# A change to a kernel

A Trainium2 kernel in Tile for eight cores. Each change is traced through the code before it is run; then its result is given, and at the end why.

## The inputs

From the reference program:

~~~python
kernel_name = 'mk_vit_tower_d1_tok_img1024_r4_126472'
~~~

The reference program's inputs, by name, type and shape, before any split over the cores:

~~~text
x: bfloat16 [16, 4, 128, 256]
L0_tok_w1: bfloat16 [32, 128]
L0_tok_b1: bfloat16 [32]
L0_tok_w2: bfloat16 [512, 32]
L0_tok_b2: bfloat16 [512]
L0_attn_Wq: bfloat16 [256, 256]
L0_attn_Wk: bfloat16 [256, 256]
L0_attn_Wv: bfloat16 [256, 256]
L0_attn_Wo: bfloat16 [256, 256]
L0_attn_rel_emb: bfloat16 [32, 16]
L0_ffn_Wg: bfloat16 [256, 8]
L0_ffn_bg: bfloat16 [8]
L0_ffn_W1: bfloat16 [8, 256, 1024]
L0_ffn_b1: bfloat16 [8, 1024]
L0_ffn_W2: bfloat16 [8, 1024, 256]
L0_ffn_b2: bfloat16 [8, 256]
~~~

## The kernel

This version passes the check below.

~~~python
import numpy as np
import ml_dtypes
import concourse.bass as bass
import concourse.tile as tile
from concourse import mybir
from concourse.libnrt import PhysicalAddress
from concourse.replica_groups import get_dma_mask_from_physical, logical_to_physical_core_id
BF = mybir.dt.bfloat16
F32 = mybir.dt.float32
ALU = mybir.AluOpType
ACT = mybir.ActivationFunctionType
AX = mybir.AxisListType
NB, G, C, D = 2, 4, 128, 256
NE, HID = 8, 1024
NA = 2
NS = 512
EPS_LN = 1e-5
EPS_MOE = 1e-12
LO, HI = 1e-25, 1e25
def input_shard_spec():
    return {"x": (("core_a", "core_b", "hbm"), None, None, None)}
def _buckets():
    rel = np.arange(-127, 128)
    nb = 16
    out = (rel > 0).astype(np.int32) * nb
    a = np.abs(rel)
    rp = np.maximum(a, 1).astype(np.float32)
    large = 8 + (np.log(rp / np.float32(8)) / np.float32(np.log(128 / 8)) * np.float32(8)).astype(np.float32)
    large = np.minimum(np.floor(large + np.float32(1e-5)).astype(np.int32), nb - 1)
    return out + np.where(a < 8, a, large)
def _consts_a():
    ident = np.eye(128)
    oh = np.zeros((128, 256))
    oh[_buckets(), np.arange(255)] = 1.0
    return np.concatenate([ident, oh], 1).astype(ml_dtypes.bfloat16)
def _consts_b():
    p = np.arange(128)
    anti = np.eye(128)[::-1]
    tri = (p[:, None] < p[None, :]).astype(np.float64)
    iota = np.broadcast_to(np.arange(512)[None, :] - 256, (128, 512)).astype(np.float64)
    iota8 = np.broadcast_to(np.arange(8)[None, :], (128, 8)).astype(np.float64)
    ones = np.ones((128, 128))
    krow = np.where(p % 32 == 16, -1.0, 0.0)[:, None] * np.ones((1, 2))
    return np.concatenate([anti, tri, iota, ones, krow, iota8], 1).astype(ml_dtypes.bfloat16)
def kernel(tc, ins, outs):
    nc = tc.nc
    out = outs[0]
    cda = nc.inline_tensor(_consts_a(), name="kconsts_a")
    cdb = nc.inline_tensor(_consts_b(), name="kconsts_b")
    import contextlib
    with contextlib.ExitStack() as es:
        sb = es.enter_context(tc.sbuf_pool(name="sb", bufs=1))
        wk = es.enter_context(tc.sbuf_pool(name="wk", bufs=2))
        pacc = es.enter_context(tc.psum_pool(name="pacc", bufs=1))
        pp = es.enter_context(tc.psum_pool(name="pp", bufs=2))
        def ps(shape, dt=F32):
            return pp.tile(shape, dt, name="ps", tag="ps", bufs=2)
        def pq(shape, dt=F32):
            return pp.tile(shape, dt, name="pq", tag="pq", bufs=4)
        def warm(n):
            junk = pq([128, 512])
            for _ in range(n):
                nc.tensor.matmul(junk[:], lhsT=ident, rhs=xs[:, 0, 0:2, :].rearrange("p g d -> p (g d)"), start=True, stop=True, skip_group_check=True)
        xs = sb.tile([128, NB, G, D], BF, name="xs")
        csta = sb.tile([128, 384], BF, name="csta")
        cstb = sb.tile([128, 906], BF, name="cstb")
        w1r = sb.tile([32, 128], BF, name="w1r")
        w2r = sb.tile([128, 128], BF, name="w2r")
        b1c = sb.tile([32, 1], BF, name="b1c")
        b2g = sb.tile([128, 4], BF, name="b2g")
        rel = sb.tile([32, 16], BF, name="rel")
        wr = [sb.tile([128, 2, 256], BF, name=f"wr{i}") for i in range(4)]
        Hk = sb.tile([128, 16, 128], BF, name="Hk")
        W1 = [sb.tile([128, 2, HID], BF, name=f"W1_{e}") for e in range(NE)]
        W2 = [sb.tile([128, 8, D], BF, name=f"W2_{e}") for e in range(NE)]
        wg = sb.tile([128, 2, NE], BF, name="wg")
        bgb = sb.tile([128, NE], BF, name="bgb")
        fb1 = sb.tile([128, HID], BF, name="fb1")
        nc.vector.memset(fb1[:], 0.0)
        fb2 = sb.tile([8, D], BF, name="fb2")
        x = ins["x"]
        nc.sync.dma_start(out=csta[:], in_=cda[:, :])
        nc.gpsimd.dma_start(out=rel[:], in_=ins["L0_attn_rel_emb"][:, :])
        nc.scalar.dma_start(out=w1r[:], in_=ins["L0_tok_w1"][:, :])
        nc.sync.dma_start(out=xs[:].rearrange("c b g d -> c (b g) d"), in_=x[:, :, :, :].rearrange("b g c d -> c (b g) d"))
        nc.gpsimd.dma_start(out=w2r[:], in_=ins["L0_tok_w2"][:, :].rearrange("(c g) h -> c (g h)", g=4))
        nc.gpsimd.dma_start(out=b1c[:], in_=ins["L0_tok_b1"][:].unsqueeze(1))
        nc.gpsimd.dma_start(out=b2g[:], in_=ins["L0_tok_b2"][:].rearrange("(c g) -> c g", g=4))
        for i, n in enumerate(["Wq", "Wk", "Wv", "Wo"]):
            nc.sync.dma_start(out=wr[i][:], in_=ins["L0_attn_" + n][:, :].rearrange("(c p) d -> p c d", p=128))
        nc.sync.dma_start(out=cstb[:], in_=cdb[:, :])
        nc.sync.dma_start(out=wg[:], in_=ins["L0_ffn_Wg"][:, :].rearrange("(k p) e -> p k e", p=128))
        nc.sync.dma_start(out=bgb[:], in_=ins["L0_ffn_bg"][:].partition_broadcast(128))
        nc.sync.dma_start(out=fb1[0:8, :], in_=ins["L0_ffn_b1"][:, :])
        nc.sync.dma_start(out=fb2[:], in_=ins["L0_ffn_b2"][:, :])
        for e in range(NE):
            nc.sync.dma_start(out=W1[e][:], in_=ins["L0_ffn_W1"][e, :, :].rearrange("(k p) h -> p k h", p=128))
            nc.sync.dma_start(out=W2[e][:], in_=ins["L0_ffn_W2"][e, :, :].rearrange("(c p) d -> p c d", p=128))
        ident = csta[:, 0:128]
        oneh = csta[:, 128:384]
        anti = cstb[:, 0:128]
        tri = cstb[:, 128:256]
        iota = cstb[:, 256:768]
        onesb = cstb[:, 768:896]
        krow = cstb[:, 896:897]
        iota8 = cstb[:, 898:906]
        qkpad = [sb.tile([128, 2, 16, 32], BF, name=f"qkpad{i}") for i in range(2)]
        nc.gpsimd.memset(qkpad[0][:], 0.0)
        nc.gpsimd.memset(qkpad[1][:], 0.0)
        vaug = sb.tile([128, NB, 16, 17], BF, name="vaug")
        nc.gpsimd.memset(vaug[:], 1.0)
        mpad = [sb.tile([128, 4, 128], BF, name=f"mpad{b}") for b in range(NB)]
        for b in range(NB):
            nc.gpsimd.memset(mpad[b][:], 0.0)
        onef = sb.tile([128, 1], F32, name="onef")
        nc.vector.memset(onef[:], 1.0)
        ind8 = sb.tile([128, NE, 256], BF, name="ind8")
        nc.gpsimd.tensor_copy(ind8[:], ident[:, 0:8].unsqueeze(2).to_broadcast([128, NE, 256]))
        mhalf = sb.tile([128, 1], F32, name="mhalf")
        nc.vector.memset(mhalf[:], -0.5)
        ETY = mybir.EngineType
        es.enter_context(tc.manual_schedule(engines={ETY.PE, ETY.Activation, ETY.DVE, ETY.Pool}))
        hbs = [None] * 4
        tpws = [None] * 4
        def hankel(i, lo=0, hi=32):
            if lo == 0:
                hbs[i] = pq([128, 32, 16])
            for kk in range(lo, hi):
                k0 = 32 * i + kk
                nc.tensor.matmul(hbs[i][:, kk, :], lhsT=oneh[0:32, k0:k0 + 128], rhs=rel[:], start=(kk == 0), stop=True, skip_group_check=True)
        def hk_evac(i):
            nc.scalar.copy(Hk[:, :, 32 * i:32 * i + 32], hbs[i][:].rearrange("p k h -> p h k"))
        w1t = sb.tile([128, 32], BF, name="w1t")
        w2t = sb.tile([32, 4, 128], BF, name="w2t")
        wT = [qkpad[0], qkpad[1], sb.tile([128, 2, 256], BF, name="wTv"), sb.tile([128, 2, 256], BF, name="wTo")]
        def weight_t(i):
            tpw = (pq if i < 2 else ps)([128, 2, 256], BF)
            for dk in range(2):
                for ec in range(2):
                    nc.tensor.transpose(tpw[:, dk, ec * 128:(ec + 1) * 128], wr[i][:, ec, dk * 128:(dk + 1) * 128], ident)
            tpws[i] = tpw
        def wt_evac(i):
            tpw = tpws[i]
            if i < 2:
                dst = qkpad[i][:, :, :, 0:16]
                src = tpw[:].rearrange("p k (h c) -> p k h c", c=16)
                if i == 0:
                    nc.scalar.mul(dst, src, 0.25)
                else:
                    nc.scalar.copy(dst, src)
            else:
                nc.scalar.copy(wT[i][:], tpw[:])
        tp = ps([128, 32], BF)
        nc.tensor.transpose(tp[:], w1r[:], ident[:32, :32])
        nc.vector.tensor_copy(w1t[:], tp[:])
        hankel(0)
        hk_evac(0)
        hankel(1)
        hk_evac(1)
        aps = ps([128, NB, 32])
        for b in range(NB):
            for g in range(G):
                for dj in range(2):
                    nc.tensor.matmul(aps[:, b, :], lhsT=xs[:, b, g, dj * 128:(dj + 1) * 128], rhs=w1t[:],
                                     start=(g == 0 and dj == 0), stop=(g == G - 1 and dj == 1))
        asb = sb.tile([128, NB, 32], F32, name="asb")
        nc.vector.tensor_copy(asb[:], aps[:])
        weight_t(0)
        wt_evac(0)
        hps = ps([32, NB])
        for b in range(NB):
            nc.tensor.matmul(hps[:, b:b + 1], lhsT=asb[:, b, :], rhs=onef[:], start=True, stop=True)
        tp = ps([32, 4, 128], BF)
        for g in range(4):
            nc.tensor.transpose(tp[:, g, :], w2r[:, g * 32:(g + 1) * 32], ident)
        weight_t(1)
        hankel(2, 0, 8)
        pre = sb.tile([32, NB], F32, name="pre")
        nc.vector.tensor_scalar(pre[:], hps[:], 1.0 / D, b1c[:], ALU.mult, ALU.add)
        sq = sb.tile([32, NB], F32, name="sq")
        nc.vector.scalar_tensor_tensor(sq[:], pre[:], 0.044715, pre[:], ALU.mult, ALU.mult)
        nc.vector.scalar_tensor_tensor(sq[:], sq[:], 1.0, pre[:], ALU.add, ALU.mult)
        nc.vector.tensor_scalar(w2t[:], tp[:], 0.5, 0.0, ALU.mult, ALU.add)
        th = sb.tile([32, NB], F32, name="th")
        nc.scalar.activation(th[:], sq[:], ACT.Tanh, scale=0.7978845608028654)
        wt_evac(1)
        hh = sb.tile([32, NB], BF, name="hh")
        nc.vector.scalar_tensor_tensor(hh[:], th[:], 1.0, pre[:], ALU.add, ALU.mult)
        lps = ps([128, NB, G])
        for g in range(G):
            nc.tensor.matmul(lps[:, :, g], lhsT=w2t[:, g, :], rhs=hh[:], start=True, stop=True)
        hankel(2, 8, 32)
        lg = sb.tile([128, NB, G], F32, name="lg")
        nc.vector.tensor_tensor(lg[:], lps[:], b2g[:].unsqueeze(1).to_broadcast([128, NB, G]), ALU.add)
        mx = sb.tile([128, NB], F32, name="mx")
        nc.vector.tensor_reduce(mx[:], lg[:], AX.X, ALU.max, negate=True)
        ex = sb.tile([128, NB, G], F32, name="ex")
        sm = sb.tile([128, NB], F32, name="sm")
        for b in range(NB):
            nc.scalar.activation(ex[:, b, :], lg[:, b, :], ACT.Exp, bias=mx[:, b:b + 1], accum_out=sm[:, b:b + 1])
        rsm = sb.tile([128, NB], F32, name="rsm")
        hk_evac(2)
        hankel(3)
        hk_evac(3)
        diag = sb.tile([128, NB, G, 128], BF, name="diag")
        acc = [pacc.tile([128, D], F32, name=f"acc{b}")[:] for b in range(NB)]
        wts = sb.tile([128, NB, G], F32, name="wts")
        def gate(b, g, two):
            if two:
                nc.vector.tensor_scalar(diag[:, b, g, :], ident, ex[:, b, g:g + 1], rsm[:, b:b + 1], ALU.mult, ALU.mult)
            else:
                nc.vector.tensor_scalar(diag[:, b, g, :], ident, wts[:, b, g:g + 1], 0.0, ALU.mult, ALU.add)
            nc.tensor.matmul(acc[b], lhsT=diag[:, b, g, :], rhs=xs[:, b, g, :], start=(g == 0), stop=False,
                             skip_group_check=True)
        def gate_w(b):
            nc.vector.tensor_scalar(wts[:, b, :], ex[:, b, :], rsm[:, b:b + 1], 0.0, ALU.mult, ALU.add)
        sts, mvs, rss = {}, {}, {}
        def bn(b, n):
            st = sts.get((b, n)) or sb.tile([128, 6], F32, name=f"st{n}{b}")
            nc.vector.bn_stats(st[:], acc[b])
            sts[b, n] = st
        def aggregate(b, n):
            mv = mvs.get((b, n)) or sb.tile([128, 2], F32, name=f"mv{n}{b}")
            nc.vector.bn_aggr(mv[:], sts[b, n][:])
            mvs[b, n] = mv
        def rstd(b, n):
            rs = rss.get((b, n)) or sb.tile([128, 1], F32, name=f"rs{n}{b}")
            nc.vector.tensor_scalar(rs[:], mvs[b, n][:, 1:2], EPS_LN, 0.0, ALU.add, ALU.add)
            nc.gpsimd.tensor_tensor(rs[:], rs[:], mhalf[:], ALU.pow)
            rss[b, n] = rs
        nc.vector.reciprocal(rsm[:, 0:1], sm[:, 0:1])
        gate(0, 0, True)
        gate_w(0)
        gate(0, 1, True)
        nc.vector.reciprocal(rsm[:, 1:2], sm[:, 1:2])
        gate(0, 2, False)
        gate_w(1)
        gate(0, 3, False)
        for g in range(G):
            gate(1, g, False)
        bn(0, 1)
        aggregate(0, 1)
        rstd(0, 1)
        bn(1, 1)
        aggregate(1, 1)
        weight_t(2)
        weight_t(3)
        wt_evac(2)
        wt_evac(3)
        def normalize(b, n, dst):
            nc.vector.tensor_scalar(dst, acc[b], mvs[b, n][:, 0:1], rss[b, n][:], ALU.subtract, ALU.mult)
        hn2 = sb.tile([128, NB, D], BF, name="hn2")
        h2T = sb.tile([128, 2, NB, 128], BF, name="h2T")
        def both(shape, name, dt=BF):
            return [sb.tile(shape, dt, name=f"{name}{b}") for b in range(NB)]
        hn = both([128, D], "hn")
        hnT = both([128, 2, 128], "hnT")
        Qs = both([128, 4, 128], "Qs")
        Ks = both([128, 4, 128], "Ks")
        P = both([128, 4, 4, 128], "P")
        rcs = sb.tile([128, NB, 16], F32, name="rcs")
        rc = [rcs[:, b, :] for b in range(NB)]
        rcc = sb.tile([128, NB, 16], F32, name="rcc")
        okr = sb.tile([128, NB, 16], BF, name="okr")
        oks = sb.tile([1, 1], F32, name="oks")
        bad = sb.tile([1, 1], mybir.dt.int32, name="bad")
        ctx = both([128, 16, 16], "ctx")
        ctxT = both([128, 2, 128], "ctxT")
        def transpose_h(b, tpx):
            for k in range(2):
                nc.tensor.transpose(tpx[:, k, :], hn[b][:, k * 128:(k + 1) * 128], ident)
            (nc.scalar.copy if b else nc.vector.tensor_copy)(hnT[b][:], tpx[:])
        def project(b, w, dst, copy):
            pj = ps([128, 4, 128])
            for j in range(4):
                for k in range(2):
                    nc.tensor.matmul(pj[:, j, :], lhsT=w[:, k, 4 * j:4 * j + 4, :].rearrange("p h c -> p (h c)"),
                                     rhs=hnT[b][:, k, :], start=(k == 0), stop=(k == 1))
            copy(dst[b][:], pj[:])
        def values(b, vps):
            for k in range(2):
                nc.tensor.matmul(vps[:, b, :, :].rearrange("p h c -> p (h c)"), lhsT=hnT[b][:, k, :], rhs=wT[2][:, k, :], start=(k == 0), stop=(k == 1))
            nc.vector.tensor_copy(vaug[:, b, :, 0:16], vps[:, b, :, :])
        Ms = [sb.tile([128, 4, 128], BF, name=f"Ms{b}") for b in range(NB)]
        def safe_scores(b):
            nc.scalar.activation(Ks[b][:], Ks[b][:], ACT.Identity, bias=krow)
            for i in range(4):
                S = ps([128, 4, 128])
                nc.tensor.matmul(S[:], lhsT=anti, rhs=Hk[:, i:16:4, :], start=True, stop=False, skip_group_check=True)
                r = slice(32 * i, 32 * i + 32)
                for j in range(4):
                    nc.tensor.matmul(S[:, j, :], lhsT=Qs[b][r, j, :], rhs=Ks[b][r, j, :], start=False, stop=True, skip_group_check=True)
                nc.vector.tensor_reduce(mpad[b][:, :, 32 * i + 16], S[:], AX.X, ALU.max)
            mps = ps([128, 4, 128])
            nc.tensor.matmul(mps[:], lhsT=ident, rhs=Qs[b][:], start=True, stop=False, skip_group_check=True)
            for j in range(4):
                nc.tensor.matmul(mps[:, j, :], lhsT=mpad[b][:, j, :], rhs=ident, start=False, stop=True, skip_group_check=True)
            nc.scalar.copy(Ms[b][:], mps[:])
            for i in range(4):
                T = ps([128, 4, 128])
                r = slice(32 * i, 32 * i + 32)
                for j in range(4):
                    nc.tensor.matmul(T[:, j, :], lhsT=Hk[:, 4 * j + i, :], rhs=anti, start=(j == 0), stop=False, skip_group_check=True)
                for j in range(4):
                    nc.tensor.matmul(T[:, j, :], lhsT=Ks[b][r, j, :], rhs=Ms[b][r, j, :], start=False, stop=True, skip_group_check=True)
                nc.scalar.activation(P[b][:, i, :, :], T[:], ACT.Exp)
        def probs_a(i, pool):
            T = pool([128, 4, 128])
            for j in range(4):
                nc.tensor.matmul(T[:, j, :], lhsT=Hk[:, 4 * j + i, :], rhs=anti, start=(j == 0), stop=False, skip_group_check=True)
            return T
        def probs_b(b, half, T):
            for j in range(4):
                for n in range(2):
                    i = 2 * half + n
                    r = slice(32 * i, 32 * i + 32)
                    nc.tensor.matmul(T[n][:, j, :], lhsT=Ks[b][r, j, :], rhs=Qs[b][r, j, :], start=False, stop=True, skip_group_check=True)
            for n in range(2):
                nc.scalar.activation(P[b][:, 2 * half + n, :, :], T[n][:], ACT.Exp)
        cxs = [None] * NB
        def check_sums():
            nc.vector.tensor_scalar(rcc[:], rcs[:], LO, HI, ALU.max, ALU.min)
            nc.vector.tensor_tensor(okr[:], rcc[:], rcs[:], ALU.is_equal)
        def count_sums():
            okp = pq([1, NB * 16])
            nc.tensor.matmul(okp[:], lhsT=onesb[:, 0:1], rhs=okr[:].rearrange("p b h -> p (b h)"), start=True, stop=True)
            return okp
        def flag_sums(okp):
            nc.vector.tensor_reduce(oks[:], okp[:], AX.X, ALU.add)
            nc.vector.tensor_scalar(bad[:], oks[:], 128.0 * NB * 16 - 0.5, 0.0, ALU.is_lt, ALU.add)
        def context(b, pool=pq):
            cx = pool([128, 16, 17])
            for i in range(4):
                for j in range(4):
                    h = 4 * j + i
                    nc.tensor.matmul(cx[:, h, :], lhsT=P[b][:, i, j, :], rhs=vaug[:, b, h, :], start=(i == 0 and j == 0), stop=True, skip_group_check=True)
            cxs[b] = cx
        def context_n(b):
            cx = cxs[b]
            nc.vector.reciprocal(rc[b], cx[:, :, 16])
            nc.vector.tensor_tensor(ctx[b][:], cx[:, :, 0:16], rc[b].unsqueeze(2).to_broadcast([128, 16, 16]), ALU.mult)
        def context_t(b, pool=pq):
            ctxf = ctx[b][:].rearrange("p h c -> p (h c)")
            tpc = pool([128, 2, 128], BF)
            for k in range(2):
                nc.tensor.transpose(tpc[:, k, :], ctxf[:, k * 128:(k + 1) * 128], ident)
            nc.scalar.copy(ctxT[b][:], tpc[:])
        def project_out(b):
            for k in range(2):
                nc.tensor.matmul(acc[b], lhsT=ctxT[b][:, k, :], rhs=wT[3][:, k, :], start=False, stop=False, skip_group_check=True)
        hc = both([128, D], "hc")
        def transpose_h2(b):
            src = hc[b][:]
            tpx = ps([128, 2, 128], BF)
            for k in range(2):
                nc.tensor.transpose(tpx[:, k, :], src[:, k * 128:(k + 1) * 128], ident)
            (nc.vector.tensor_copy if b else nc.scalar.copy)(h2T[:, :, b, :], tpx[:])
        normalize(0, 1, hn[0][:])
        rstd(1, 1)
        tpx1 = pq([128, 2, 128], BF)
        A = [probs_a(0, pq), probs_a(1, pq)]
        transpose_h(0, ps([128, 2, 128], BF))
        normalize(1, 1, hn[1][:])
        project(0, wT[1], Ks, nc.scalar.copy)
        project(0, wT[0], Qs, nc.vector.tensor_copy)
        transpose_h(1, tpx1)
        B = [probs_a(2, pq)]
        project(1, wT[1], Ks, nc.vector.tensor_copy)
        probs_b(0, 0, A)
        project(1, wT[0], Qs, nc.vector.tensor_copy)
        B.append(probs_a(3, pq))
        probs_b(0, 1, B)
        A = [probs_a(0, pq), probs_a(1, pq)]
        probs_b(1, 0, A)
        vps = pq([128, NB, 16, 16])
        values(0, vps)
        A = [probs_a(2, ps), probs_a(3, ps)]
        probs_b(1, 1, A)
        values(1, vps)
        context(0)
        context_n(0)
        warm(1)
        context(1)
        warm(1)
        context_t(0)
        context_n(1)
        warm(1)
        check_sums()
        context_t(1)
        project_out(0)
        bn(0, 2)
        warm(1)
        project_out(1)
        okp = count_sums()
        aggregate(0, 2)
        bn(1, 2)
        nm0 = sb.tile([128, 1], F32, name="nm0")
        def center(b):
            if b == 0:
                nc.vector.tensor_scalar(nm0[:], mvs[0, 2][:, 0:1], -1.0, 0.0, ALU.mult, ALU.add)
                nc.scalar.activation(hc[0][:], acc[0], ACT.Identity, bias=nm0[:])
            else:
                nc.vector.tensor_scalar(hc[1][:], acc[1], mvs[1, 2][:, 0:1], 0.0, ALU.subtract, ALU.add)
        center(0)
        rstd(0, 2)
        aggregate(1, 2)
        center(1)
        rstd(1, 2)
        flag_sums(okp)
        b1t = sb.tile([128, NE, 4], F32, name="b1t")
        tpb = pq([128, 4, NE])
        for c in range(4):
            nc.tensor.matmul(tpb[:, c, :], lhsT=fb1[:, c * 128:(c + 1) * 128], rhs=ident[:, 0:NE], start=True, stop=True)
        warm(3)
        transpose_h2(0)
        gl = sb.tile([128, NB, NE], F32, name="gl")
        top = sb.tile([128, NB, 8], F32, name="top")
        idx = sb.tile([128, NB, 8], mybir.dt.uint32, name="idx")
        eq = sb.tile([128, NB, 2, NE], BF, name="eq")
        lt = sb.tile([128, NB, 2, NE], BF, name="lt")
        i8 = iota8.unsqueeze(1).to_broadcast([128, 2, NE])
        gpss = [None] * NB
        def router(b):
            gpss[b] = ps([128, NE])
            for k in range(2):
                nc.tensor.matmul(gpss[b][:], lhsT=h2T[:, k, b, :], rhs=wg[:, k, :], start=(k == 0), stop=(k == 1))
        def logits(b):
            nc.vector.scalar_tensor_tensor(gl[:, b, :], gpss[b][:], rss[b, 2][:], bgb[:], ALU.mult, ALU.add)
        def top8(b):
            nc.vector.max(top[:, b, :], gl[:, b, :])
        def top_idx(b):
            nc.vector.max_index(idx[:, b, :], top[:, b, :], gl[:, b, :])
        def choices(b, dst, op):
            ib = idx[:, b, 0:2].unsqueeze(2).to_broadcast([128, 2, NE])
            nc.vector.tensor_tensor(dst[:, b, :, :], i8, ib, op)
        rps = {}
        def ranks():
            pps = pq([128, NB, NE])
            cps = pq([1, 2, NE])
            for b in range(NB):
                for r in range(2):
                    nc.tensor.matmul(pps[:], lhsT=onesb, rhs=lt[:, b, r, :].unsqueeze(1).to_broadcast([128, NB, NE]), start=(b == 0 and r == 0), stop=False, skip_group_check=True)
                    nc.tensor.matmul(pps[:, b, :], lhsT=tri, rhs=eq[:, b, r, :], start=False, stop=False, skip_group_check=True)
            for r in range(2):
                nc.tensor.matmul(pps[:, 1, :], lhsT=onesb, rhs=eq[:, 0, r, :], start=False, stop=(r == 1), skip_group_check=True)
            for v, src in enumerate((eq, lt)):
                for b in range(NB):
                    for r in range(2):
                        nc.tensor.matmul(cps[:, v, :], lhsT=onesb[:, 0:1], rhs=src[:, b, r, :], start=(v == 0 and b == 0 and r == 0), stop=(b == 1 and r == 1), skip_group_check=True)
            return pps, cps
        transpose_h2(1)
        router(0)
        router(1)
        ge = sb.tile([128, NB, NE], F32, name="ge")
        def select():
            for f in (logits, top8):
                for b in range(NB):
                    f(b)
            nc.vector.tensor_tensor(ge[:], top[:], top[:, :, 0:1].to_broadcast([128, NB, NE]), ALU.subtract)
            for b in range(NB):
                top_idx(b)
            for b in range(NB):
                choices(b, eq, ALU.is_equal)
            for b in range(NB):
                choices(b, lt, ALU.is_gt)
            for b in range(NB):
                nc.scalar.activation(hn2[:, b, :], hc[b][:], ACT.Copy, scale=rss[b, 2][:])
            nc.scalar.activation(ge[:], ge[:], ACT.Exp)
        nc.scalar.copy(b1t[:].rearrange("p e c -> p c e"), tpb[:])
        select()
        warm(5)
        _, flag = nc.values_load_multi_w_load_instructions(
            bad[0:1, 0:1], engines=[ETY.PE, ETY.Activation, ETY.DVE, ETY.Pool, ETY.SP], min_val=0, max_val=1,
            skip_runtime_bounds_check_because="a comparison's 0 or 1")
        with tc.If(flag[0] != 0, preferred_fallthrough_block=False):
            if True:
                for b in range(NB):
                    for g in range(G):
                        nc.tensor.matmul(acc[b], lhsT=diag[:, b, g, :], rhs=xs[:, b, g, :], start=(g == 0), stop=False, skip_group_check=True)
                for b in range(NB):
                    safe_scores(b)
                    context(b, ps)
                    context_n(b)
                    context_t(b, ps)
                    project_out(b)
                    bn(b, 2)
                    aggregate(b, 2)
                    center(b)
                    rstd(b, 2)
                    transpose_h2(b)
                for b in range(NB):
                    router(b)
                select()
        pps, cps = ranks()
        gpre = sb.tile([128, 1], F32, name="gpre")
        nc.scalar.activation(gpre[:], ge[:, 0, 0:1], ACT.Gelu)
        warm(3)
        sall = sb.tile([128, NB], F32, name="sall")
        ssel = sb.tile([128, NB], F32, name="ssel")
        pm = sb.tile([128, NB, 2, NE], F32, name="pm")
        for b in range(NB):
            nc.vector.scalar_tensor_tensor(pm[:, b, :, :], pps[:, b, :].unsqueeze(1).to_broadcast([128, 2, NE]), -256.0, eq[:, b, :, :], ALU.add, ALU.mult)
        pos = sb.tile([128, NB, 2], F32, name="pos")
        nc.vector.tensor_reduce(pos[:], pm[:], AX.X, ALU.add)
        E = sb.tile([128, NB, 2, NS], BF, name="E")
        for hf in range(2):
            cs = slice(256 * hf, 256 * hf + 256)
            for b in range(NB):
                for r in range(2):
                    nc.vector.tensor_scalar(E[:, b, r, cs], iota[:, cs], pos[:, b, r:r + 1], 0.0, ALU.is_equal, ALU.add)
            if hf == 0:
                cnt = sb.tile([1, 2, NE], mybir.dt.int32, name="cnt")
                nc.vector.tensor_scalar(cnt[:, 0, :], cps[:, 0, :], 1.0, 0.0, ALU.max, ALU.add)
                nc.vector.tensor_copy(cnt[:, 1, :], cps[:, 1, :])
        nc.vector.tensor_reduce(sall[:], ge[:], AX.X, ALU.add)
        nc.vector.tensor_reduce(ssel[:], ge[:, :, 0:2], AX.X, ALU.add)
        nc.vector.scalar_tensor_tensor(ssel[:], sall[:], EPS_MOE, ssel[:], ALU.mult, ALU.max)
        nc.vector.reciprocal(ssel[:], ssel[:])
        gt = sb.tile([128, NB, 2], F32, name="gt")
        nc.vector.tensor_tensor(gt[:], ge[:, :, 0:2], ssel[:].unsqueeze(2).to_broadcast([128, NB, 2]), ALU.mult)
        why = "counts and offsets of 512 choices"
        def loads(eng, v, e0, e1, lo, hi):
            _, vals = nc.values_load_multi_w_load_instructions(
                cnt[:, v, e0:e1], engines=[eng], min_val=lo, max_val=hi, skip_runtime_bounds_check_because=why)
            return list(vals)
        def shapes(eng, ety, *kinds):
            v = loads(ety, 0, 0, 8, 1, 256)
            for regs, steps in kinds:
                for e0 in (0, 4):
                    eng.move_shape(regs[e0:e0 + 4], [((steps[0], n),) + steps[1:] for n in v[e0:e0 + 4]])
        ONE, PAIR = (1,), (1, (256, 2))
        xgs = [None] * NE
        hts = [None] * NE
        offs = [0] * NE
        pregs = [nc.tensor.shape_register(e) for e in range(NE)]
        aregs = [nc.scalar.shape_register(e) for e in range(NE)]
        apair = [nc.scalar.shape_register(NE + e) for e in range(NE)]
        vregs = [nc.vector.shape_register(e) for e in range(NE)]
        xsrt = sb.tile([128, 2, NS + 256], BF, name="xsrt")
        nc.gpsimd.memset(xsrt[:, :, NS:], 0.0)
        ysrt = sb.tile([128, 2, NS + 256], BF, name="ysrt")
        yts = [sb.tile([128, 2, 256], BF, name=f"yt{i}") for i in range(2)]
        for yt in yts:
            nc.gpsimd.memset(yt[:], 0.0)
        for hf in range(2):
            xp = [pq([128, 256]) for k in range(2)]
            cs = slice(256 * hf, 256 * hf + 256)
            for k in range(2):
                for n in range(4):
                    nc.tensor.matmul(xp[k][:], lhsT=hn2[:, n // 2, k * 128:(k + 1) * 128], rhs=E[:, n // 2, n % 2, cs], start=(n == 0), stop=(n == 3))
            nc.scalar.copy(xsrt[:, 0, cs], xp[0][:])
            (nc.vector.tensor_copy if hf else nc.scalar.copy)(xsrt[:, 1, cs], xp[1][:])
            if hf == 0:
                shapes(nc.scalar, ETY.Activation, (aregs, ONE), (apair, PAIR))
                offs[1:8] = loads(ETY.DVE, 1, 1, 8, 0, NS)
        def prep(e):
            if e == 0:
                xgs[e] = xsrt[:, :, 0:256]
            else:
                xg = wk.tile([128, 2, 256], BF, name="xg", bufs=4)
                nc.vector.tensor_copy(xg[:], xsrt[:, :, bass.ds(offs[e], 256)])
                xgs[e] = xg[:]
        def up(e):
            ht = wk.tile([128, 8, 256], BF, name="ht", bufs=2)
            for c2 in range(4):
                hp = pq([128, 2, 256])
                for cc in range(2):
                    c = 2 * c2 + cc
                    o = hp[:, cc, :].shape_from_register(pregs[e])
                    if c2 >= NA:
                        nc.tensor.matmul(o, lhsT=fb1[:, c * 128:(c + 1) * 128], rhs=ind8[:, e, :].shape_from_register(pregs[e]), start=True, stop=False)
                    for k in range(2):
                        nc.tensor.matmul(o, lhsT=W1[e][:, k, c * 128:(c + 1) * 128], rhs=xgs[e][:, k, :].shape_from_register(pregs[e]), start=(k == 0 and c2 < NA), stop=(k == 1))
                if c2 < NA:
                    for cc in range(2):
                        c = 2 * c2 + cc
                        nc.scalar.activation(ht[:, c, :].shape_from_register(aregs[e]), hp[:, cc, :].shape_from_register(aregs[e]), ACT.Gelu, bias=b1t[:, e, c:c + 1])
                else:
                    nc.scalar.activation(ht[:, 2 * c2:2 * c2 + 2, :].shape_from_register(apair[e]), hp[:].shape_from_register(apair[e]), ACT.Gelu)
            hts[e] = ht
        def down(e):
            yp = ps([128, 2, 256])
            for dj in range(2):
                for c in range(8):
                    nc.tensor.matmul(yp[:, dj, :].shape_from_register(pregs[e]), lhsT=W2[e][:, c, dj * 128:(dj + 1) * 128],
                                     rhs=hts[e][:, c, :].shape_from_register(pregs[e]), start=(c == 0), stop=(c == 7))
            def store():
                yt = yts[e % 2]
                nc.vector.tensor_copy(yt[:].shape_from_register(vregs[e]), yp[:].shape_from_register(vregs[e]))
                nc.vector.tensor_copy(ysrt[:, :, bass.ds(offs[e], 256)] if e else ysrt[:, :, 0:256], yt[:])
            return store
        GT = sb.tile([128, NB, 4, 128], BF, name="GT")
        gtb = sb.tile([128, NB, 2], BF, name="gtb")
        nc.vector.tensor_copy(gtb[:], gt[:])
        Es = sb.tile([128, NB, NS], BF, name="Es")
        for b in range(NB):
            nc.gpsimd.tensor_tensor(Es[:, b, :], E[:, b, 0, :], E[:, b, 1, :], ALU.add)
        gs = sb.tile([128, 4], F32, name="gs")
        gd = sb.tile([128, NB, NE], BF, name="gd")
        gdT = sb.tile([8, NB, 128], BF, name="gdT")
        def gates(b):
            gp = ps([128, 4, 128], BF)
            for t in range(4):
                nc.tensor.transpose(gp[:, t, :], Es[:, b, t * 128:(t + 1) * 128], ident)
            nc.vector.tensor_tensor(GT[:, b, :, :], gp[:], gs[:].unsqueeze(2).to_broadcast([128, 4, 128]), ALU.mult)
        def slot_gates():
            sp = ps([128, 4])
            for t in range(4):
                for n in range(4):
                    nc.tensor.matmul(sp[:, t:t + 1], lhsT=E[:, n // 2, n % 2, t * 128:(t + 1) * 128], rhs=gtb[:, n // 2, n % 2:n % 2 + 1], start=(n == 0), stop=(n == 3))
            nc.vector.tensor_copy(gs[:], sp[:])
        def gate_bias():
            gp = ps([8, NB, 128], BF)
            for b in range(NB):
                nc.tensor.transpose(gp[:, b, :], gd[:, b, :], ident)
            nc.vector.tensor_copy(gdT[:], gp[:])
        def gate_bias_out():
            for b in range(NB):
                nc.tensor.matmul(acc[b], lhsT=gdT[:, b, :], rhs=fb2[:], start=False, stop=False, skip_group_check=True)
        shapes(nc.tensor, ETY.PE, (pregs, ONE))
        prep(0)
        shapes(nc.vector, ETY.DVE, (vregs, PAIR))
        prep(1)
        up(0)
        prep(2)
        def gate_cols(b):
            nc.vector.tensor_scalar(gd[:, b, :], eq[:, b, 0, :], gt[:, b, 0:1], 0.0, ALU.mult, ALU.add)
            nc.vector.scalar_tensor_tensor(gd[:, b, :], eq[:, b, 1, :], gt[:, b, 1:2], gd[:, b, :], ALU.mult, ALU.add)
        ys = {}
        def collect(t, copy):
            tp = pq([128, D], BF)
            for dj in range(2):
                nc.tensor.transpose(tp[:, dj * 128:(dj + 1) * 128], ysrt[:, dj, t * 128:(t + 1) * 128], ident)
            ys[t] = sb.tile([128, D], BF, name=f"y{t}")
            copy(ys[t][:], tp[:])
        for e in range(NE):
            if e + 3 < NE:
                prep(e + 3)
            if e + 1 < NE:
                up(e + 1)
            if e == 1:
                slot_gates()
            if e == 2:
                gates(0)
            if e == 3:
                gate_bias()
            if e == 4:
                gates(1)
                gate_bias_out()
            store = down(e)
            if e == NE - 1:
                collect(0, nc.scalar.copy)
                collect(1, nc.scalar.copy)
            store()
            if e == NE - 1:
                for t in range(2):
                    for b in range(NB):
                        nc.tensor.matmul(acc[b], lhsT=GT[:, b, t, :], rhs=ys[t][:], start=False, stop=False, skip_group_check=True)
                collect(2, nc.vector.tensor_copy)
                collect(3, nc.scalar.copy)
            if e < 2:
                gate_cols(e)
        for b in range(NB):
            for t in (2, 3):
                nc.tensor.matmul(acc[b], lhsT=GT[:, b, t, :], rhs=ys[t][:], start=False, stop=(t == 3), skip_group_check=True)
        mine = [sb.tile([128, D], BF, name=f"mine{b}") for b in range(NB)]
        every = [sb.tile([128, 8, D], BF, name=f"every{b}") for b in range(NB)]
        nc.vector.tensor_copy(mine[0][:], acc[0])
        nc.scalar.copy(mine[1][:], acc[1])
        ov = out[:, :, :].rearrange("(r b) p d -> b p r d", b=NB)
        with tc.collective(replica_groups=[list(range(8))], shared_outs=[ev[:] for ev in every], sems=2 * NB) as cc:
            for arm in tc.SwitchCoreId([ETY.Pool, ETY.SP, ETY.Activation], n=512):
                rank = arm.logical % 8
                root = PhysicalAddress.from_phys(logical_to_physical_core_id(arm.logical - rank, arm.node_id_4), node_id=arm.node_id_4)
                if rank:
                    mask = get_dma_mask_from_physical(arm.pa.phys, root.phys)
                    for b in range(NB):
                        cc.remote_dma(every[b][:, rank, :], mine[b][:], remote_sem=cc.sems[2 * b + rank // 4],
                                      pid=root.pnc, routing_id=root.rid, dma_engine_mask=mask)
                else:
                    cc.wait_entry_barrier(synchronizes=[ev[:] for ev in every])
                    engs = [nc.sync, nc.scalar]
                    for b in range(NB):
                        engs[b].dma_start(out=ov[b, :, 0, :], in_=mine[b][:])
                    for b in range(NB):
                        for k in range(2):
                            grp = range(4 * k + (k == 0), 4 * k + 4)
                            inc = 0
                            for r in grp:
                                peer = logical_to_physical_core_id(arm.logical + r, arm.node_id_4)
                                inc += get_dma_mask_from_physical(peer, arm.pa.phys).bit_count()
                            cc.wait_inc(cc.sems[2 * b + k], inc, acquire=[every[b][:, grp[0]:grp[-1] + 1, :]])
                    for b in range(NB):
                        for k in range(2):
                            grp = range(4 * k + (k == 0), 4 * k + 4)
                            engs[k].dma_start(out=ov[b, :, grp[0]:grp[-1] + 1, :], in_=every[b][:, grp[0]:grp[-1] + 1, :])
~~~

## The check

Each version is built for the chip and then run in the instruction-level simulator with its race detector on. The run must end, and the outputs must be finite and agree with the reference within bounds. A version can fail by a data race, a semaphore race, a deadlock, NaN or inf, wrong values, a read of memory that it has not written, or a refusal by the build. The simulator fills memory that was never written with NaN and refuses most reads of bytes that still belong to an earlier tile. Tile gives a tile its slot at its first write; tiles of one tag take their slots in the order in which the code first writes them, while other ready work may be reordered; a deadlock over slots is found when the kernel is built.

## Change 1, to the kernel above

~~~diff
--- before.py
+++ after.py
@@ -553,6 +553,7 @@
             if hf == 0:
                 shapes(nc.scalar, ETY.Activation, (aregs, ONE), (apair, PAIR))
                 offs[1:8] = loads(ETY.DVE, 1, 1, 8, 0, NS)
+                (aoff,) = loads(ETY.Activation, 1, 7, 8, 0, NS)
         def prep(e):
             if e == 0:
                 xgs[e] = xsrt[:, :, 0:256]
@@ -579,12 +580,17 @@
                     nc.scalar.activation(ht[:, 2 * c2:2 * c2 + 2, :].shape_from_register(apair[e]), hp[:].shape_from_register(apair[e]), ACT.Gelu)
             hts[e] = ht
         def down(e):
-            yp = ps([128, 2, 256])
+            last = e == NE - 1
+            yp = [ps([128, 256]), ps([128, 256])] if last else ps([128, 2, 256])
             for dj in range(2):
                 for c in range(8):
-                    nc.tensor.matmul(yp[:, dj, :].shape_from_register(pregs[e]), lhsT=W2[e][:, c, dj * 128:(dj + 1) * 128],
+                    nc.tensor.matmul((yp[dj][:] if last else yp[:, dj, :]).shape_from_register(pregs[e]), lhsT=W2[e][:, c, dj * 128:(dj + 1) * 128],
                                      rhs=hts[e][:, c, :].shape_from_register(pregs[e]), start=(c == 0), stop=(c == 7))
             def store():
+                if last:
+                    nc.scalar.copy(ysrt[:, 0, bass.ds(aoff, 256)], yp[0][:])
+                    nc.vector.tensor_copy(ysrt[:, 1, bass.ds(offs[e], 256)], yp[1][:])
+                    return
                 yt = yts[e % 2]
                 nc.vector.tensor_copy(yt[:].shape_from_register(vregs[e]), yp[:].shape_from_register(vregs[e]))
                 nc.vector.tensor_copy(ysrt[:, :, bass.ds(offs[e], 256)] if e else ysrt[:, :, 0:256], yt[:])
~~~

### Trace

1. The diff, in order.
 - Hunk 1 (at `hf == 0`): `(aoff,) = loads(ETY.Activation, 1, 7, 8, 0, NS)` reads `cnt[:, 1, 7:8]` into an Activation register.
 - Hunk 2a: for `e == 7`, `yp` becomes two `[128, 256]` F32 tiles of tag `ps` (two of its two slots) in place of one `[128, 2, 256]`.
 - Hunk 2b: the matmul output is `yp[dj][:]` or `yp[:, dj, :]`, still with `shape_from_register(pregs[e])`.
 - Hunk 2c: for `e == 7`, `store()` skips `yt` and copies `yp[0][:]` by ScalarE and `yp[1][:]` by VectorE straight into `ysrt`.

2. The new register. `cnt[:, 1, :]` is written by `nc.vector.tensor_copy(cnt[:, 1, :], cps[:, 1, :])` before the `xsrt` loop, so index 7 exists under that name. `loads` returns a list of one, which the one-element unpacking accepts. ScalarE uses `aoff` and VectorE uses `offs[7]`, each loaded on its own engine. Both come from the same word, so the offsets agree.

3. Do two `ps` tiles at once starve the tag of slots? Down(5) and down(6) hold the earlier allocations. Their `store()` calls precede down(7) in the code and read only PSUM results already being produced. yp[0] waits for down(5)'s reader and yp[1] for down(6)'s. Neither reader depends on down(7), and `collect` uses `pq`. There is no cycle.

4. Are the two copies in conflict on a bank? Each tile is padded to one bank, so ScalarE reads one bank and VectorE another. The Trainium skill's PSUM page makes collisions a matter of bank and quadrant, and these banks differ. Both engines may read PSUM, and the bf16 destination is SBUF. Legal.

5. Do writes to `ysrt` stay in bounds and ordered? The width is 512+256 = 768; the largest offset is 512, and 512+256 = 768 fits. Plane 0 is now written by ScalarE after VectorE's `store()` of e = 6, whose 256-column span runs over expert 7's region. These are accesses to one tile tracked by Tile, so a cross-engine wait is generated. The later `collect(2)` and `collect(3)` read the same tile and likewise wait.

6. What do the copies read? The writes go through `(yp[dj][:]...).shape_from_register(pregs[e])`. With `ONE = (1,)`, `pregs[7]` has shape `[(1, n)]`, where n = `max(count, 1)` for expert 7. There are 2·256 = 512 choices over 8 experts, so n averages 64. It is 256 only if every token chooses expert 7. With n = 64, each of the 16 matmuls writes columns 0..63, bytes 0..255 per partition, of its tile.

7. The readers are `yp[0][:]` and `yp[1][:]`, with no `shape_from_register`: 256 columns, bytes 0..1023. Who wrote bytes 256..1023 under this tile? `start=(c == 0)` does not: the Trainium skill's PSUM page says first_mm clears only the bits of the bank and leaves unwritten bytes with their old data. No memset touches `yp`. So columns 64..255 have no writer in this tile.

8. What lies there? The `ps` slots rotated through projections (`pj`, 2 KiB), `gp` of `gates` (bytes 0..1023), `sp`, and the earlier `yp`. Those columns hold bytes of such earlier tiles. The check refuses most reads of bytes that still belong to an earlier tile.

9. The old route avoided this. `yt[:].shape_from_register(vregs[e])` from `yp[:].shape_from_register(vregs[e])` read only n columns per plane, and the full-width copy then read `yt`, which `nc.gpsimd.memset(yt[:], 0.0)` had filled. Removing `yt` for e = 7 removes that cover.

10. Would the junk alter results if the read were allowed? Offset 7 plus expert 7's count is 512, so columns n..255 land in `ysrt` at 512 and above (from 513 on if the count is 0, with one computed column at 512). `collect` reads only 0..511. The output would be right, so wrong values is not the mode; the read itself is the fault.

11. Forecast: registers, slots, banks, bounds and order close. The full-width read of partly written PSUM tiles occurs on every schedule unless n = 256, and is met at the ScalarE copy of `yp[0]` first. The expected failure is a read of bytes holding another tile's data. The remaining doubt is whether the check tracks a register-shaped matmul output per byte.

Verdict before the run: it reads memory that it has not written, or goes out of bounds (chance of passing: 14 in 100).

### Result

The version read memory that it had not written, or went out of bounds.

~~~text
concourse.bass_interp.WorkerFailure: Worker process crashed during simulation: 1 (exit code 1), 2 (exit code 1), 3 (exit code 1), 4 (exit code 1), 5 (exit code 1), 6 (exit code 1), 7 (exit code 1), 8 (exit code 1)
Worker 1 raised RuntimeError: Attempt to read data for psum tensor ps_1634 (id: 124) accessed memory that's potentially conflicting with
- ps_585 (line 57, id: 29)
- ps_700 (line 57, id: 42)
- ps_1338 (line 57, 
~~~

## Trying a fix

Steps 7 and 8 found it. The message, cut after ps_1338, refuses a read of `ps_1634`, likely one of expert 7's `yp` tiles, over bytes last held by ps_585, ps_700 and ps_1338. Each `yp` tile needs a full-width writer before its register-shaped matmuls.

~~~diff
--- before.py
+++ after.py
@@ -583,4 +583,7 @@
             last = e == NE - 1
             yp = [ps([128, 256]), ps([128, 256])] if last else ps([128, 2, 256])
+            if last:
+                for t in yp:
+                    nc.vector.memset(t[:], 0.0)
             for dj in range(2):
                 for c in range(8):
~~~

The memsets give all 256 F32 columns of both tiles an owner, and `start=(c == 0)` then overwrites only the counted columns. Both split copies stay. Each memset takes the slot on VectorE after the `store()` calls of experts 5 and 6, so no slot cycle forms and no tile is added. The remaining risk is a fault hidden until now in the ScalarE write at `aoff`, whose range and ordering look sound. Chance of passing: 88 in 100.

The patched version passed the check.

The run confirms that a full-width `memset` of both tiles ends the refusal. It does not show the results on a chip, where the patched version was not run. The message calls the three named tiles potentially conflicting; it does not show that they were the last to hold the bytes. The patch ends the read of stale bytes and keeps both split copies. By the code it changes no output value, since those columns are never collected. In return, expert 7's matmuls now wait for VectorE to finish `store()` of expert 6. "needs a full-width writer" is too strong: readers shaped to the counted columns are another place to mend, not run here.

## Why change 1 failed

Rule (the check's text): the simulator refuses most reads of bytes that still belong to an earlier tile.

Before the change, `yt[:].shape_from_register(vregs[e])` took from `yp` only the columns that the matmuls had written, and the full-width copy read `yt`, filled by `nc.gpsimd.memset(yt[:], 0.0)`.

By the code only the checker objects: expert 7's offset plus its count is 512, so the stale columns land at 512 or beyond in `ysrt`, and `collect` reads only 0..511. The failing version was not run on a chip.

The trace in hindsight. The forecast was right, by the real cause. Steps 6, 7 and 9 decided it, with the conclusion of step 8.

Step 8 is false in at least one item. It lists `sp` among what fills columns 64..255, but `sp` is `[128, 4]` F32, 16 bytes, so it covers bytes 0..15 and reaches none of bytes 256..1023.

Recounted and holding: 512 choices, average 64, 16 matmuls, 768 columns of `ysrt`.

The failure settles the doubt of step 11: the check does tell register-shaped matmul output from the rest of the tile. The pass of the patched version, which only adds full-width writes, agrees. Which copy is met first stays open.

To carry over. When a change drops a staging tile behind a matmul whose output is shaped by a register, compare the columns each new reader takes with those the register-shaped matmul writes, and find who wrote the rest of the tile.
